# A change to a kernel

A Trainium2 kernel in raw Bass. Each change is traced through the code before it is run; then its result is given, and at the end why.

## The inputs

From the reference program:

~~~python
kernel_name = 'mk_xattn_seq_d2_seqx_r4_96d7f4'
~~~

The reference program's inputs, by name, type and shape:

~~~text
x: float32 [8, 256, 512]
ctx_2048: float32 [8, 256, 512]
L0_xattn_theta_w: float32 [128, 256]
L0_xattn_theta_b: float32 [128]
L0_xattn_phi_w: float32 [128, 256]
L0_xattn_phi_b: float32 [128]
L0_xattn_g_w: float32 [128, 256]
L0_xattn_g_b: float32 [128]
L0_xattn_w_w: float32 [256, 128]
L0_xattn_w_b: float32 [256]
L0_xattn_bn_gamma: float32 [256]
L0_xattn_bn_beta: float32 [256]
L0_xattn_bn_mean: float32 [256]
L0_xattn_bn_var: float32 [256]
L1_xattn_ln1_w: float32 [512]
L1_xattn_ln1_b: float32 [512]
L1_xattn_ln2_w: float32 [512]
L1_xattn_ln2_b: float32 [512]
L1_xattn_maa_x: float32 [512]
L1_xattn_maa_w: float32 [512]
L1_xattn_maa_k: float32 [512]
L1_xattn_maa_v: float32 [512]
L1_xattn_maa_r: float32 [512]
L1_xattn_maa_g: float32 [512]
L1_xattn_maa_w1: float32 [512, 160]
L1_xattn_maa_w2: float32 [5, 32, 512]
L1_xattn_time_decay: float32 [512]
L1_xattn_decay_w1: float32 [512, 64]
L1_xattn_decay_w2: float32 [64, 512]
L1_xattn_faaaa: float32 [32, 16, 1]
L1_xattn_Wr: float32 [512, 512]
L1_xattn_Wk: float32 [512, 512]
L1_xattn_Wv: float32 [512, 512]
L1_xattn_Wg: float32 [512, 512]
L1_xattn_Wo: float32 [512, 512]
L1_xattn_gn_w: float32 [512]
L1_xattn_gn_b: float32 [512]
L1_xattn_fmaa_k: float32 [512]
L1_xattn_fmaa_r: float32 [512]
L1_xattn_fWk: float32 [512, 512]
L1_xattn_fWr: float32 [512, 512]
L1_xattn_fWv: float32 [512, 512]
~~~

## The kernel

This version passes the check below. Parts that the changes do not touch are left out, as marked.

~~~python
from contextlib import ExitStack
import concourse.bass as bass
from concourse import mybir
from concourse.alu_op_type import AluOpType as ALU
ACT = mybir.ActivationFunctionType
F32 = mybir.dt.float32
AX = mybir.AxisListType
P = 128
EPS = 1e-5
S = 16
CHANNEL_VECTORS = ["ln1_w", "ln1_b", "ln2_w", "ln2_b", "maa_x", "maa_w", "maa_k", "maa_v", "maa_r", "maa_g",
                   "time_decay", "faaaa", "gn_w", "gn_b", "fmaa_k", "fmaa_r"]
BN_VECTORS = ["w_b", "bn_gamma", "bn_beta", "bn_mean", "bn_var"]
SQUARE = ["Wk", "Wv", "Wr", "Wg", "Wo", "fWk", "fWr", "fWv"]
def build_xattn_rwkv(nc, x_d, ctx_d, shift_d, s0_d, chan_d, bnv_d, theta_b_d, pgb_d, thetaT_d, pgT_d, ww_d,
                     maa_w1_d, maa_w2_d, dec_w1_d, low_w_d, square_d, ident_d, ones16_d, half_d, out_d):
    B, L, C = x_d.shape
    CT = C // P
    TT = L // P
    F = CT * L
    H = F // 2
    CI = P
    G = P // S
    DM, DD = 32, 64
    CHUNK = 512
    INTRA = [1, 2, 4, 8]
    LAST_OF = {1: 0, 2: 1, 4: 2, 8: 4}
    NB = P // S
    NSLOT = L // S
    MIXES = ["w", "k", "v", "r", "g"]
    SLOT_OF = {"w": 0, "k": 1, "v": 2, "r": 0, "g": 1}
    VISITS = [1, 2, 4, 8, 8]
    N_VISITS = len(VISITS)
    N_WEIGHED = [2, CT, CT, CT, CT]
    N_PRODS = [0, 2, CT, CT, CT]
    N_RED = 2 + 3 * CT
    AHEAD = [1, 2, 3]
    with ExitStack() as ctx:
        def sb(name, shape):
            return ctx.enter_context(nc.sbuf_tensor(name, shape, F32))
        def ps(name, shape):
            return ctx.enter_context(nc.psum_tensor(name, shape, F32))
        def sem(name):
            return ctx.enter_context(nc.semaphore(name))
# ... lines 45 to 54 left out
        dec_w1 = sb("dec_w1", [P, CT, DD])
        sq_w = {n: sb("sq_" + n, [P, CT, C]) for n in SQUARE}
        ident = sb("ident", [P, P + 96])
        ones16 = sb("ones16", [P, P])
# ... lines 59 to 81 left out
        dec = sb("dec", [P, L])
        xmix = sb("xmix", [P, 3, CT, L])
        W = sb("W", [P, F])
        K = sb("K", [P, F])
        RA = sb("RA", [P, F])
# ... lines 87 to 94 left out
        RP = sb("RP", [P, CT, 2, L])
# ... lines 96 to 107 left out
        CHPA = ps("CHPA", [P, 2048])
        PB = ps("PB", [P, 1024])
        PC = ps("PC", [P, 1024])
        CH, PA = CHPA[:, 0:1024], CHPA[:, 1024:2048]
        x1_rows = nc.dram_tensor("x1_rows", [B, P, TT * C], F32, kind="Internal").ap()
        ww = tmix[:].rearrange("p (t c) -> p t c", t=TT)
        wv_mean = yred[:, 0:CT * C // S]
        D = [prod[:, 2 + ct // 2, (ct % 2) * L:(ct % 2 + 1) * L] for ct in range(CT)]
        MIX_ROWS = [[(m, maa_w2, tmix), ((m + 2) % 4, maa_w2, tmix2)] for m in range(4)]
        MIX_ROWS += [[(2, low_w, tmix_g), (3, low_w, tmix_g)]]
        MIX_COL = [[0, 1, 2, 3]] * 4 + [[0, 1, 0, 1]]
        rr = xc[:].rearrange("p c t -> p (c t)")[:, 0:F]
        krow = prod[:, 0:TT]
        U = av[:].rearrange("p two (c k) -> p (two c) k", c=CT // 2)
        squares = prod[:, 0:TT]
        s0_mean = hvar[:].rearrange("p t h -> p (t h)")[:, 0:B * CT]
        def vec(name, ct):
            i = CHANNEL_VECTORS.index(name)
            return chan[:, i, ct:ct + 1]
        def cols(t):
            return t.rearrange("p (c t) -> p c t", c=CT)
# ... lines 129 to 144 left out
        dec_mm, dec2_mm, k_mm, v_mm, r_mm, g_mm = (sem(n) for n in ["dec_mm", "dec2_mm", "k_mm", "v_mm", "r_mm", "g_mm"])
        dec_ready, decay_exp, W_ready, K_ready, vT_ready, R_ready, gtanh_ready, gate_ready = (
            sem(n) for n in ["dec_ready", "decay_exp", "W_ready", "K_ready", "vT_ready", "R_ready", "gtanh_ready",
                             "gate_ready"])
# ... lines 149 to 156 left out
        hsq_ready, hvar_ready, hstd_ready, hrstd_ready, yn_ready = (
            sem(n) for n in ["hsq_ready", "hvar_ready", "hstd_ready", "hrstd_ready", "yn_ready"])
        y_turned, ya_ready, yg_ready, wo_mm, x2_ready, bn2_stat, bn2_aggr, rstd2_ready, z2_ready, z2_turned, xc_ready = (
            sem(n) for n in ["y_turned", "ya_ready", "yg_ready", "wo_mm", "x2_ready", "bn2_stat", "bn2_aggr",
                             "rstd2_ready", "z2_ready", "z2_turned", "xc_ready"])
        sxc_ready, xk2_ready, xr2_ready, fk_mm, relu_ready, kk_ready, fr_mm, sig_ready, fv_mm, ff_scaled = (
            sem(n) for n in ["sxc_ready", "xk2_ready", "xr2_ready", "fk_mm", "relu_ready", "kk_ready", "fr_mm",
# ... lines 164 to 168 left out
        def ahead(s):
            return s in AHEAD
        def layer1(s):
            if ahead(s):
                return PC, sqb, first_a[:, 0:C], first_a[:, C:C + CI], first_a[:, C + CI:C + CI + L], x_a
            return PA, zbuf, theta, att, wa, x
        def kept(s):
            if ahead(s):
                return x1_ahead, 16 * (AHEAD.index(s) + 1)
            return x1_kept, 16 * (1 + sum(1 for b in range(s) if not ahead(b)))
        def weighed(u, v):
            return sum(N_WEIGHED) * u + sum(N_WEIGHED[0:v])
        def pool_prods(u, h):
            return sum(N_PRODS) * u + sum(n for n, level in zip(N_PRODS, VISITS) if level <= h)
        def pairs(t, h, lo, n, odd):
            return t[:, lo:lo + n].rearrange("p (n two h) -> p n two h", two=2, h=h)[:, :, odd, :]
        def by_pair(ap, h):
            return ap.rearrange("p (n i j) -> p n i j", i=h, j=h)
        def part_of_visit(v, ct):
            h = VISITS[v]
            return ct * L + (v - VISITS.index(h)) * P, (P if h == 8 else L)
        def halves(t, h, odd):
            return t.rearrange("p (n two h) -> p n two h", two=2, h=h)[:, :, odd, :]
        def one_apart(t, odd):
            return t[:].rearrange("p (c n two) -> p c n two", c=CT, two=2)[:, :, :, odd]
        def sums(lo, hi):
            return CHPA[:].rearrange("p (c m) -> p c m", c=CT)[:, :, lo:hi]
        def blocks_of(t, e):
            return t.rearrange("p c (n e x) -> p c n e x", e=2, x=S)[:, :, :, e, :]
        WOFF = {2: 0, 4: F // 2, 8: F // 2 + F // 4}
        def wblocks(h):
            t = W[:] if h == 1 else wprod[:, WOFF[h]:WOFF[h] + F // h]
            return t.rearrange("p (n two) -> p n two", two=2)
        def wfactor(h, odd):
            n = F // (2 * h)
            return wblocks(h)[:, :, odd:odd + 1].to_broadcast([P, n, h])
        block = ctx.enter_context(nc.Block())
        @block.sync
        def _(sp):
            def load_ctx(s):
                if not s:
                    return
                sp.wait_ge(pg_mm, s)
                sp.dma_start(ctx_t[:], ctx_d[s].rearrange("(t p) c -> p t c", p=P)).then_inc(ctx_in, 16)
            def load_ahead_ctx(s):
                if not ahead(s):
                    return
                if s > AHEAD[0]:
                    sp.wait_ge(pg_mm, s)
                sp.dma_start(ctx_a, ctx_d[s].rearrange("(t p) c -> p t c", p=P)).then_inc(ctx_ahead, 16)
            def load_ahead_x(s):
                if not ahead(s):
                    return
                if s > AHEAD[0]:
                    sp.wait_ge(*kept(s - 1))
                sp.dma_start(x_a[:], x_d[s].rearrange("(t p) c -> p t c", p=P)).then_inc(x_ahead, 16)
            def load_x(s):
                if not s:
                    return
                if not ahead(s - 1):
                    sp.wait_ge(*kept(s - 1))
                sp.wait_ge(z1_ready, s)
                if ahead(s):
                    sp.wait_ge(*kept(s))
                    sp.dma_start(x[:].rearrange("p t c -> p (t c)"), x1_rows[s]).then_inc(x_in, 16)
                else:
                    sp.dma_start(x[:], x_d[s].rearrange("(t p) c -> p t c", p=P)).then_inc(x_in, 16)
            def keep_x1(s):
                sp.wait_ge(x1_ready, TT * (s + 1))
                rows = layer1(s)[5]
                sp.dma_start(x1_rows[s], rows[:].rearrange("p t c -> p (t c)")).then_inc(kept(s)[0], 16)
            def bring_x1(c):
                sp.wait_ge(*kept(c))
                if c:
                    sp.wait_ge(out_stored, 16 * c)
                else:
                    sp.wait_ge(*kept(AHEAD[-1]))
                sp.dma_start(x2[:].rearrange("p t c -> p (t c)"), x1_rows[c]).then_inc(x1_back, 16)
            def store(c):
                sp.wait_ge(out_ready, TT * (c + 1))
                sp.dma_start(out_d[c].rearrange("(t p) c -> p t c", p=P), x2[:]).then_inc(out_stored, 16)
            sp.dma_start(ctx_t[:], ctx_d[0].rearrange("(t p) c -> p t c", p=P)).then_inc(ctx_in, 16)
            sp.dma_start(pg_bias[:], pgb_d.partition_broadcast(P)).then_inc(w_bias, 16)
            sp.dma_start(x[:], x_d[0].rearrange("(t p) c -> p t c", p=P)).then_inc(x_in, 16)
            sp.dma_start(thetaT[:], thetaT_d.rearrange("(t p) c -> p t c", p=P)).then_inc(w_theta, 16)
            sp.dma_start(theta_b[:], theta_b_d).then_inc(w_theta, 16)
            load_ahead_ctx(AHEAD[0])
            load_ahead_x(AHEAD[0])
            for n in SQUARE:
                sp.dma_start(sq_w[n][:], square_d[SQUARE.index(n)].rearrange("(t p) c -> p t c", p=P)).then_inc(w_sq[n], 16)
            def program():
                load_ahead_ctx(2)
                keep_x1(0)
                load_ahead_ctx(3)
                keep_x1(1)
                load_ahead_x(2)
                load_x(1)
                keep_x1(2)
                load_ahead_x(3)
                keep_x1(3)
                load_x(2)
                load_x(3)
                bring_x1(0)
                load_ctx(4)
                load_x(4)
                store(0)
                bring_x1(1)
                load_ctx(5)
                keep_x1(4)
                load_x(5)
                store(1)
                bring_x1(2)
                load_ctx(6)
                keep_x1(5)
                load_x(6)
                store(2)
                bring_x1(3)
                load_ctx(7)
                keep_x1(6)
                load_x(7)
                store(3)
                bring_x1(4)
                store(4)
                bring_x1(5)
                keep_x1(7)
                store(5)
                bring_x1(6)
                store(6)
                bring_x1(7)
                store(7)
            program()
            sp.wait_ge(out_stored, 16 * B)
        @block.tensor
        def _(pe):
            def keep_warm(bank, n):
                for _ in range(n):
                    pe.matmul(bank[:, 0:L], dec[:, 0:P], dec[:], start=True, stop=True)
            def a_phi_g(s, half, *free):
                out, c_in = layer1(s)[0], ctx_a if ahead(s) else ctx_t
                if half:
                    pass
                elif ahead(s):
                    pe.wait_ge(ctx_ahead, 16 * (AHEAD.index(s) + 1))
                    if s > AHEAD[0]:
                        pe.wait_ge(x1_ready, TT * s)
                else:
                    if s == 0:
                        pe.wait_ge(const_set, 3)
                        keep_warm(CH, 4)
                    pe.wait_ge(ctx_in, kept(s)[1])
                    if s == 0:
                        pe.wait_ge(w_pg, 16)
                for f in free:
                    pe.wait_ge(*f)
                for m in [2 * half, 2 * half + 1]:
                    for kt in range(TT):
                        mm = pe.matmul(out[:, m * 256:(m + 1) * 256], c_in[:, kt, m * P:(m + 1) * P], pgT[:, kt, :],
                                       start=(kt == 0), stop=(kt == TT - 1))
                if half:
                    mm.then_inc(pg_mm, 1)
            def a_att(s, *free):
                out, pg = layer1(s)[0:2]
                pe.wait_ge(pg_ready, s + 1)
                for f in free:
                    pe.wait_ge(*f)
                for m in range(CT):
                    mm = pe.matmul(out[:, 0:CI], pg[:, m * 256 + CI:(m + 1) * 256], pg[:, m * 256:m * 256 + CI],
                                   start=(m == 0), stop=(m == CT - 1))
                mm.then_inc(att_mm, 1)
            def a_theta(s, *free):
                out, rows = layer1(s)[0], layer1(s)[5]
                if ahead(s):
                    pe.wait_ge(x_ahead, 16 * (AHEAD.index(s) + 1))
                else:
                    pe.wait_ge(x_in, 16 * (s + 1))
                pe.wait_ge(pg_ready, s + 1)
                if s == 0:
                    pe.wait_ge(w_theta, 32)
                for f in free:
                    pe.wait_ge(*f)
                for kt in range(TT):
                    mm = pe.matmul(out[:, C:2 * C], thetaT[:, kt, :], rows[:, kt, :], start=(kt == 0), stop=(kt == TT - 1))
                mm.then_inc(theta_mm, 1)
            def a_wa(s, *free):
                out, at = layer1(s)[0], layer1(s)[3]
                pe.wait_ge(att_ready, s + 1)
                for f in free:
                    pe.wait_ge(*f)
                if s == 0:
                    pe.wait_ge(wwT_ready, 1)
                pe.matmul(out[:, CI:CI + L], at[:], wwT[:], start=True, stop=True).then_inc(wa_mm, 1)
            def a_x1(s, *free):
                out, th, w = layer1(s)[0], layer1(s)[2], layer1(s)[4]
                pe.wait_ge(theta_ready, s + 1)
                for f in free:
                    pe.wait_ge(*f)
                pe.wait_ge(wa_ready, s + 1)
                for t in range(TT):
                    pe.matmul(out[:, t * C:(t + 1) * C], w[:, t * P:(t + 1) * P], th[:],
                              start=True, stop=True).then_inc(x1_mm, 1)
            def turn_rows(rows, out, signal):
                for ct in range(CT):
                    for t in range(TT):
                        mm = pe.transpose(out[:, ct * L + t * P:ct * L + (t + 1) * P],
                                          rows[:, t * C + ct * P:t * C + (ct + 1) * P], ident[:, 0:P])
                mm.then_inc(signal, 1)
            def turn_columns(columns, out, t, signal):
                for ct in range(CT):
                    mm = pe.transpose(out[:, t * C + ct * P:t * C + (ct + 1) * P],
                                      columns[:, ct * L + t * P:ct * L + (t + 1) * P], ident[:, 0:P])
                mm.then_inc(signal, 1)
            def turn_values(values, t):
                for ct in range(CT):
                    lo = 32 * ct
                    mm = pe.matmul(CH[:, t * C + ct * P:t * C + (ct + 1) * P], values[:, ct * L + t * P:ct * L + (t + 1) * P],
                                   ident[:, lo:lo + P], start=(ct == 0), stop=False, is_transpose=True, skip_group_check=True)
                return mm
            def a_turn(s, *free):
                pe.wait_ge(z1_ready, s + 1)
                for f in free:
                    pe.wait_ge(*f)
                turn_rows(zbuf, PA, z1_turned)
            def a_ranks(a):
# ... lines 392 to 405 left out
            def a_mix(a, step, *free):
                for f in free:
                    pe.wait_ge(*f)
                for ct in [0, 2, 1, 3]:
                    mm = mix_columns(PA, step, ct)
                mm.then_inc(mix_mm, 1)
            def mix_columns(out, step, ct):
                g, w2, t = MIX_ROWS[step][ct // 2]
                rows = slice(DM * g, DM * (g + 1))
                return pe.matmul(out[:, ct * L:(ct + 1) * L], w2[rows, MIX_COL[step][ct] * P:(MIX_COL[step][ct] + 1) * P],
                                 t[rows], start=True, stop=True)
            def a_first_mixes(a, *free):
                pe.wait_ge(tmix_ready, 7 * (a + 1))
                for f in free:
                    pe.wait_ge(*f)
                for lo in range(2):
                    for out, step in [(PA, 0), (PB, 1)]:
                        for ct in [lo, lo + 2]:
                            mm = mix_columns(out, step, ct)
                        if lo:
                            mm.then_inc(mix_mm, 1)
            def columns_tile(out, mt, w, rhs, signal, ready, values):
                for kt in range(CT):
                    if mt == 0:
                        pe.wait_ge(ready, values[kt])
                    mm = pe.matmul(out[:, mt * L:(mt + 1) * L], w[:, kt, mt * P:(mt + 1) * P], rhs[:, kt, :],
                                   start=(kt == 0), stop=(kt == CT - 1))
                if mt % 2:
                    mm.then_inc(signal, 1)
            def rows_part(out, t, part, w, lhs, signal):
                for kt in [2 * part, 2 * part + 1]:
                    mm = pe.matmul(out[:, t * C:(t + 1) * C], lhs[:, kt, t * P:(t + 1) * P], w[:, kt, :],
                                   start=(kt == 0), stop=(kt == CT - 1))
                if part:
                    mm.then_inc(signal, 1)
            def a_decay(a):
                pe.wait_ge(mix_scaled, 10 * a + 4)
                for kt in range(CT):
                    pe.wait_ge(mix_ready, 10 * a + 1 + kt // 2)
                    for th in range(TT):
                        mm = pe.matmul(PB[DD * th:DD * (th + 1), 0:P], dec_w1[:, kt, :], xmix[:, 0, kt, th * P:(th + 1) * P],
                                       start=(kt == 0), stop=(kt == CT - 1))
                mm.then_inc(dec_mm, 1)
            def a_decay2(a):
                pe.wait_ge(dec_ready, 4 * (a + 1))
                pe.wait_ge(tmix_ready, 7 * (a + 1))
                for ct in [0, 2, 1, 3]:
                    rows = slice(DD * (ct // 2), DD * (ct // 2 + 1))
                    mm = pe.matmul(PB[:, ct * L:(ct + 1) * L], low_w[rows, ct * P:(ct + 1) * P], dec[rows],
                                   start=True, stop=True)
                    if ct % 2:
                        mm.then_inc(dec2_mm, 1)
            def a_key(a, mt):
                if mt % 2 == 0:
                    pe.wait_ge(decay_exp, 4 * a + mt + 2)
                    if a == 0:
                        pe.wait_ge(w_sq["Wk"], 16)
                columns_tile(PB, mt, sq_w["Wk"], xmix[:, 1], k_mm, mix_ready, [10 * a + 3 + kt // 2 for kt in range(CT)])
            def a_value(a, mt):
                if mt % 2 == 0:
                    pe.wait_ge(K_ready, 2 * a + mt // 2 + 1)
                    if a == 0:
                        pe.wait_ge(wv_centred, 1)
                columns_tile(PB, mt, sq_w["Wv"], xmix[:, 2], v_mm, mix_ready, [10 * a + 5 + kt // 2 for kt in range(CT)])
            def a_receptance(a, mt):
                if mt % 2 == 0:
                    pe.wait_ge(vT_ready, 2 * a + mt // 2 + 1)
                    if a == 0:
                        pe.wait_ge(w_sq["Wr"], 16)
                columns_tile(PB, mt, sq_w["Wr"], xmix[:, 0], r_mm, mix_ready, [10 * a + 7 + kt // 2 for kt in range(CT)])
            def a_gate(a, mt):
                if mt % 2 == 0:
                    pe.wait_ge(R_ready, 2 * a + mt // 2 + 1)
                    if a == 0:
                        pe.wait_ge(w_sq["Wg"], 16)
                columns_tile(PB, mt, sq_w["Wg"], xmix[:, 1], g_mm, mix_ready, [10 * a + 9 + kt // 2 for kt in range(CT)])
            def b_visit(u, v, *free):
                if v == 0:
                    if u == 0:
                        pe.wait_ge(w_const, 32)
                    else:
                        pe.wait_ge(yn_ready, TT * u)
                    pe.wait_ge(prod_dve, 2 * (u + 1))
                else:
                    pe.wait_ge(av_ready, weighed(u, v))
                for f in free:
                    pe.wait_ge(*f)
                if v:
                    pe.wait_ge(prod_pool, sum(N_PRODS) * u + sum(N_PRODS[0:v + 1]))
                n = [L + P, L, CHUNK, CHUNK, CHUNK][v]
                for q in range(4):
                    rows = slice(32 * q, 32 * (q + 1))
                    for ct in range(CT):
                        o = 32 * ((q + ct) % 4)
                        mm = pe.matmul(CHPA[o:o + 32, ct * CHUNK:ct * CHUNK + n], ones16[rows, rows], prod[rows, ct, 0:n],
                                       start=True, stop=True)
                        if q == 3:
                            mm.then_inc(chunk_mm, 1)
            def b_turn_k(u):
                pe.wait_ge(av_ready, weighed(u + 1, 0))
                pe.wait_ge(K_up, 4 * (u + 1))
                for t in range(TT):
                    turn_columns(K, CH, t, k_turned)
            def b_turn_v(u):
                for t in range(TT):
                    pe.wait_ge(krow_ready, TT * u + t + 1)
                    turn_values(vT, t).then_inc(v_turned, 1)
            def b_sums(u, t):
                pe.wait_ge(vrow_ready, 4 * (u + 1))
                if t:
                    pe.wait_ge(U_ready, 8 * u + 4)
                for g in [0, 2, 1, 3]:
                    if g % 2:
                        pe.wait_ge(sum_begun, 4 * u + 2 * t + g // 2 + 1)
                    ne = 1 if t == 1 and g == 3 else 2
                    rows = slice(32 * g, 32 * (g + 1))
                    for ct in range(CT):
                        for q in range(4):
                            c = slice(ct * P + 32 * q, ct * P + 32 * (q + 1))
                            o = CH[32 * q:32 * (q + 1)].rearrange("p (n c k) -> p n c k", c=CT, k=32)[:, 2 * g:2 * g + ne, ct, :]
                            mm = pe.matmul(o, krow[rows, t, c], vz[rows, t, 0:ne, c], start=True, stop=True)
                    mm.then_inc(sum_mm if g % 2 else sum_begun, 1)
            def b_reads(u, t):
                if t == 0:
                    pe.wait_ge(yint_ready, len(INTRA) * (u + 1))
                    pe.wait_ge(U_ready, 8 * (u + 1))
                turn_values(yint, t)
                if t == 0:
                    pe.wait_ge(st_ready, 8 * (u + 1))
                    pe.wait_ge(st_odd, 8 * (u + 1))
                    pe.wait_ge(R_kept, 4 * (u + 1))
                for ct in range(CT):
                    for hh in range(2):
                        for q in range(4):
                            o = t * C + ct * P + hh * P // 2
                            mm = pe.matmul(CH[32 * q:32 * (q + 1), o:o + P // 2],
                                           RP[:, ct, hh, t * P + 32 * q:t * P + 32 * (q + 1)], st[:, ct, hh, 4 * t + q, :],
                                           start=False, stop=True, skip_group_check=True)
                mm.then_inc(read_mm, 1)
            def turn_rows_half(rows, t, out, signal):
                for ct in range(CT):
                    mm = pe.transpose(out[:, t * C + ct * P:t * C + (ct + 1) * P], rows[:, t * C + ct * P:t * C + (ct + 1) * P],
                                      ident[:, 0:P])
                mm.then_inc(signal, 1)
            def c_turn_y(c, t):
                pe.wait_ge(yn_ready, TT * c + t + 1)
                if c:
                    pe.wait_ge(ff_scaled, TT * (c - 1) + t + 1)
                else:
                    pe.wait_ge(x1_ready, TT * (AHEAD[-1] + 1))
                turn_rows_half(y, t, PC, y_turned)
            def c_wo(c, t, part):
                if part == 0:
                    pe.wait_ge(yg_ready, TT * c + t + 1)
                    if c == 0:
                        pe.wait_ge(wo_half, 1)
                for kt in [2 * part, 2 * part + 1]:
                    mm = pe.matmul(PC[:, t * C:(t + 1) * C], y[:, t * C + kt * P:t * C + (kt + 1) * P], sq_w["Wo"][:, kt, :],
                                   start=(kt == 0), stop=(kt == CT - 1))
                if part:
                    mm.then_inc(wo_mm, 1)
            def c_turn(c, t):
                pe.wait_ge(z2_ready, TT * c + t + 1)
                turn_rows_half(sqb, t, PC, z2_turned)
            def c_key(c, mt):
                if mt % 2 == 0:
                    if c == 0:
                        pe.wait_ge(w_sq["fWk"], 16)
                columns_tile(PC, mt, sq_w["fWk"], cols(sqb[:]), fk_mm, xk2_ready, [CT * c + kt + 1 for kt in range(CT)])
            def c_receptance(c, t, part):
                if part == 0:
                    pe.wait_ge(relu_ready, 2 * c + t + 1)
                    if c == 0:
                        pe.wait_ge(w_sq["fWr"], 16)
                pe.wait_ge(xr2_ready, CT * c + 2 * part + 2)
                rows_part(PC, t, part, sq_w["fWr"], sxc, fr_mm)
            def c_value(c, t, part):
                if part == 0:
                    pe.wait_ge(kk_ready, 2 * (c + 1))
                    pe.wait_ge(sig_ready, TT * c + t + 1)
                    if c == 0:
                        pe.wait_ge(w_sq["fWv"], 16)
                rows_part(PC, t, part, sq_w["fWv"], cols(kk[:]), fv_mm)
            def setup(s):
                if s != 0:
                    return
                pe.wait_ge(w_ident, 16)
                pe.wait_ge(ww_scaled, TT)
                for t in range(TT):
                    mm = pe.transpose(PB[:, 512 + t * P:512 + (t + 1) * P], ww[:, t, :], ident[:, 0:P])
                mm.then_inc(ww_turned, 1)
            def program():
                a_phi_g(0, 0)
                a_phi_g(0, 1)
                setup(0)
                a_phi_g(1, 0)
                a_phi_g(1, 1)
                a_theta(0)
                a_att(0)
                a_att(1)
                a_wa(0)
                a_wa(1)
                a_x1(0)
                a_theta(1)
                a_turn(0, (x1_ready, 2))
                a_x1(1)
                a_ranks(0)
                a_phi_g(2, 0)
                a_first_mixes(0, (xa_ready, 5))
                a_phi_g(2, 1)
                a_mix(0, 2, (mix_scaled, 2))
                a_decay(0)
                a_att(2)
                a_decay2(0)
                a_mix(0, 3, (mix_scaled, 6))
                a_key(0, 0)
                a_key(0, 1)
                a_key(0, 2)
                a_key(0, 3)
                a_value(0, 0)
                a_value(0, 1)
                a_mix(0, 4, (mix_scaled, 8))
                a_value(0, 2)
                a_value(0, 3)
                a_turn(1, (mix_scaled, 10))
                a_receptance(0, 0)
                a_receptance(0, 1)
                a_receptance(0, 2)
                a_receptance(0, 3)
                a_gate(0, 0)
                a_gate(0, 1)
                b_visit(0, 0, (xa_ready, 10))
                a_gate(0, 2)
                a_gate(0, 3)
                b_visit(0, 1)
                a_theta(2)
                a_ranks(1)
                a_wa(2)
                a_x1(2)
                a_first_mixes(1, (av_ready, 6))
                a_phi_g(3, 0)
                b_visit(0, 2, (mix_scaled, 12))
                a_decay(1)
                a_phi_g(3, 1)
                a_decay2(1)
                a_mix(1, 2, (av_ready, 10))
                a_key(1, 0)
                b_visit(0, 3, (mix_scaled, 16))
                a_att(3)
                a_key(1, 1)
                a_key(1, 2)
                a_wa(3)
                b_visit(0, 4)
                a_theta(3)
# ... lines 660 to 1088 left out
        def _(act):
            def a_theta(s):
                out, th = layer1(s)[0], layer1(s)[2]
                act.wait_ge(theta_mm, s + 1)
                if s == 0:
                    act.wait_ge(w_theta, 32)
                elif s != AHEAD[0]:
                    act.wait_ge(x1_mm, TT * s)
                act.activation(th[:], out[:, C:2 * C], ACT.Identity, bias=theta_b[:, 0:1]).then_inc(theta_ready, 1)
            def a_att(s):
                out, at = layer1(s)[0], layer1(s)[3]
                act.wait_ge(att_mm, s + 1)
                act.activation(at[:], out[:, 0:CI], ACT.Copy, scale=1.0 / C).then_inc(att_ready, 1)
            def a_xa(s):
                act.wait_ge(z1_turned, s + 1)
                if s:
                    act.wait_ge(mix_ready, 10 * s)
                else:
                    act.wait_ge(w_chan, 16)
                    act.wait_ge(w_shift, 16)
                act.activation(xa[:, :, 0:1], shift[:, s, 1, :].unsqueeze(2), ACT.Copy).then_inc(xa_ready, 1)
                for ct in range(CT):
                    act.activation(xa[:, ct, 1:L + 1], PA[:, ct * L:(ct + 1) * L], ACT.Identity,
                                   bias=vec("ln1_b", ct), scale=vec("ln1_w", ct)).then_inc(xa_ready, 1)
            def a_ranks(a):
                act.wait_ge(rank_mm, a + 1)
                act.activation(tmix[:], PB[:, 512:768], ACT.Tanh).then_inc(tmix_ready, 1)
                act.activation(tmix2[2 * DM:P], PB[0:2 * DM, 512:768], ACT.Tanh).then_inc(tmix_ready, 1)
                act.activation(tmix2[0:2 * DM], PB[2 * DM:P, 512:768], ACT.Tanh).then_inc(tmix_ready, 1)
                for g in [2, 3]:
                    for th in range(TT):
                        act.activation(tmix_g[DM * g:DM * (g + 1), th * P:(th + 1) * P], PB[DM * th:DM * (th + 1), 768:768 + P],
                                       ACT.Tanh).then_inc(tmix_ready, 1)
            def a_decay(a):
                act.wait_ge(dec_mm, a + 1)
                for g in range(2):
                    for th in range(TT):
                        act.activation(dec[DD * g:DD * (g + 1), th * P:(th + 1) * P], PB[DD * th:DD * (th + 1), 0:P],
                                       ACT.Tanh).then_inc(dec_ready, 1)
            def a_decay2(a):
                if a:
                    act.wait_ge(wprod_ready, 4 * (a - 1) + 1)
                    act.wait_ge(R_up, 4 * (a - 1) + 1)
                    act.wait_ge(K_up, 4 * (a - 1) + 1)
                for ct in range(CT):
                    act.wait_ge(dec2_mm, 2 * a + ct // 2 + 1)
                    act.activation(W[:, ct * L:(ct + 1) * L], PB[:, ct * L:(ct + 1) * L], ACT.Exp,
                                   bias=vec("time_decay", ct)).then_inc(decay_exp, 1)
                act.wait_ge(decay_exp, 4 * (a + 1))
                act.activation(W[:], W[:], ACT.Exp, scale=-1.0).then_inc(W_ready, 1)
            def a_key(a):
                if a:
                    act.wait_ge(k_turned, TT * a)
                for half in range(2):
                    h = slice(half * H, (half + 1) * H)
                    act.wait_ge(k_mm, 2 * a + half + 1)
                    act.activation(K[:, h], PB[:, h], ACT.Copy).then_inc(K_ready, 1)
            def a_value(a):
                if a:
                    act.wait_ge(v_turned, TT * a)
                    act.wait_ge(av_ready, weighed(a, 0))
                for half in range(2):
                    h = slice(half * H, (half + 1) * H)
                    act.wait_ge(v_mm, 2 * a + half + 1)
                    act.activation(vT[:, h], PB[:, h], ACT.Copy).then_inc(vT_ready, 1)
            def a_receptance(a):
                if a:
                    act.wait_ge(R_up, 4 * a)
                    act.wait_ge(R_kept, 4 * a)
                    act.wait_ge(prod_pool, pool_prods(a - 1, 8))
                for half in range(2):
                    h = slice(half * H, (half + 1) * H)
                    act.wait_ge(r_mm, 2 * a + half + 1)
                    act.activation(RA[:, h], PB[:, h], ACT.Copy).then_inc(R_ready, 1)
            def a_gate(a):
                if a > 1:
                    act.wait_ge(yg_ready, TT * (a - 1))
                for half in range(2):
                    h = slice(half * H, (half + 1) * H)
                    act.wait_ge(g_mm, 2 * a + half + 1)
                    act.activation(gate[:, a % 2, h], PB[:, h], ACT.Tanh, scale=0.5).then_inc(gtanh_ready, 1)
            def b_keep_r(u):
                act.wait_ge(R_up, 4 * (u + 1))
                act.wait_ge(edge_set, 3)
                if u:
                    act.wait_ge(read_mm, TT * u)
                for e in range(2):
                    for hh in range(2):
                        src, dst = slice(64 * hh, 64 * (hh + 1)), slice(64 * e, 64 * (e + 1))
                        act.activation(blocks_of(RP[dst, :, hh, :], e), blocks_of(cols(RA[src]), e), ACT.Copy).then_inc(R_kept, 1)
            def b_block_decay(u):
                act.wait_ge(wprod_ready, 4 * (u + 1))
                act.wait_ge(chunk_mm, N_VISITS * CT * (u + 1))
                act.wait_ge(edge_set, 3)
                for ct in range(CT):
                    act.activation(D[ct].rearrange("p (t n) -> p t n", t=S),
                                   wblock[:, ct, 0:NSLOT].unsqueeze(1).to_broadcast([P, S, NSLOT]),
                                   ACT.Copy).then_inc(D_ready, 1)
            def b_krow(u):
                act.wait_ge(chunk_mm, N_VISITS * CT * (u + 1))
                for t in range(TT):
                    act.wait_ge(k_turned, TT * u + t + 1)
                    act.activation(krow[:, t, :], CH[:, t * C:(t + 1) * C], ACT.Copy).then_inc(krow_ready, 1)
            def b_vrow(u):
                act.wait_ge(w_const, 32)
                if u:
                    act.wait_ge(sum_mm, 4 * u)
                for t in range(TT):
                    act.wait_ge(v_turned, TT * u + t + 1)
                    for e in range(2):
                        act.activation(vz[:, t, e, :], CH[:, t * C:(t + 1) * C], ACT.Copy,
                                       scale=half[:, e:e + 1]).then_inc(vrow_ready, 1)
            def b_first(u):
                act.wait_ge(red_ready, N_RED * (u + 1))
                act.wait_ge(s0_centred, 1)
                act.activation(U.rearrange("p c (t n) -> p c t n", n=NSLOT)[:, :, :, 0:1],
                               s0[:, u * CT:(u + 1) * CT, :].unsqueeze(3), ACT.Copy).then_inc(U_first, 1)
            def b_sums(u, t):
                act.wait_ge(red_ready, N_RED * (u + 1))
                act.wait_ge(w_const, 32)
                n = NB if t == 0 else NB - 1
                for ct in range(CT):
                    act.wait_ge(sum_mm, 4 * u + 2 * t + 2)
                    src = CH[:].rearrange("p (n c e k) -> p c e k n", c=CT, e=2, k=S)[:, ct, :, :, 0:n]
                    act.activation(U[:, ct, :].rearrange("p (k n) -> p k n", n=NSLOT)[:, :, NB * t + 1:NB * t + 1 + n],
                                   src[:, 0], ACT.Copy, scale=half[:, 0:1]).then_inc(U_half, 1)
            def b_expand(u, q, e):
                act.wait_ge(scanned, CT * (u + 1))
                act.wait_ge(edge_set, 3)
                if u:
                    act.wait_ge(read_mm, TT * u)
                src, dst, lo = slice(32 * q, 32 * (q + 1)), 64 * e + 32 * (q % 2), 32 * (q % 2)
                blocks = U[src].rearrange("p c (k n e) -> p c n e k", n=NSLOT // 2, e=2)[:, :, :, e, :]
                act.activation(st[dst:dst + 32, :, q // 2, :, lo:lo + S], blocks, ACT.Copy,
                               scale=half[src, 0:1]).then_inc(st_ready, 1)
            def b_square(u, t):
                act.wait_ge(read_mm, TT * u + t + 1)
                act.wait_ge(sum_mm, 4 * (u + 1))
                act.activation(squares[:, t, :], CH[:, t * C:(t + 1) * C], ACT.Square, scale=0.25).then_inc(hsq_ready, 1)
            def b_std(u, t):
                act.wait_ge(hvar_ready, TT * u + t + 1)
                act.activation(hvar[:, t, :], hvar[:, t, :], ACT.Sqrt, bias=eps_c[:, 0:1]).then_inc(hstd_ready, 1)
            def c_affine(c, t):
                act.wait_ge(y_turned, TT * c + t + 1)
                for ct in range(CT):
                    h = slice(t * C + ct * P, t * C + (ct + 1) * P)
                    act.activation(y[:, h], PC[:, h], ACT.Identity, bias=vec("gn_b", ct),
                                   scale=vec("gn_w", ct)).then_inc(ya_ready, 1)
            def c_xc(c, t):
                act.wait_ge(z2_turned, TT * c + t + 1)
                if c:
                    act.wait_ge(ff_scaled, TT * c)
                if t == 0:
                    act.activation(xc[:, :, 0:1], shift[:, c, 0, :].unsqueeze(2), ACT.Copy).then_inc(xc_ready, 1)
                for ct in range(CT):
                    act.activation(xc[:, ct, 1 + t * P:1 + (t + 1) * P], PC[:, t * C + ct * P:t * C + (ct + 1) * P], ACT.Identity,
                                   bias=vec("ln2_b", ct), scale=vec("ln2_w", ct)).then_inc(xc_ready, 1)
            def c_relu(c):
                if c:
                    act.wait_ge(fv_mm, TT * c)
                for half in range(2):
                    h = slice(half * H, (half + 1) * H)
                    act.wait_ge(fk_mm, 2 * c + half + 1)
                    act.activation(kk[:, h], PC[:, h], ACT.Relu).then_inc(relu_ready, 1)
                for half in range(2):
                    h = slice(half * H, (half + 1) * H)
                    act.wait_ge(relu_ready, 2 * c + half + 1)
                    act.activation(kk[:, h], kk[:, h], ACT.Square).then_inc(kk_ready, 1)
            def c_sig(c):
                act.wait_ge(xr2_ready, CT * (c + 1))
                for t in range(TT):
                    h = slice(t * C, (t + 1) * C)
                    act.wait_ge(fr_mm, TT * c + t + 1)
                    act.activation(rr[:, h], PC[:, h], ACT.Tanh, scale=0.5).then_inc(sig_ready, 1)
            def setup(s):
                if s != 0:
                    return
                act.wait_ge(w_sq["Wo"], 16)
                act.activation(sq_w["Wo"][:], sq_w["Wo"][:], ACT.Copy, scale=0.5).then_inc(wo_half, 1)
            act.dma_start(pgT[:], pgT_d.rearrange("(t p) c -> p t c", p=P)).then_inc(w_pg, 16)
            act.dma_start(bnv[:], bnv_d).then_inc(w_bn, 16)
# ... lines 1270 to 1566 left out
        def _(dve):
            def a_phi_g(s):
                out, pg = layer1(s)[0:2]
                dve.wait_ge(pg_mm, s + 1)
                if s == 0:
                    dve.wait_ge(w_bias, 16)
                elif not ahead(s):
                    dve.wait_ge(rank_mm, s)
                dve.tensor_tensor(pg[:].rearrange("p (m c) -> p m c", m=CT), out[:].rearrange("p (m c) -> p m c", m=CT),
                                  pg_bias[:].unsqueeze(1).to_broadcast([P, CT, 2 * CI]), ALU.add).then_inc(pg_ready, 1)
            def a_wa(s):
                out, w = layer1(s)[0], layer1(s)[4]
                dve.wait_ge(wa_mm, s + 1)
                dve.tensor_copy(w[:], out[:, CI:CI + L]).then_inc(wa_ready, 1)
            def a_x1(s):
                out, rows = layer1(s)[0], layer1(s)[5]
                for t in range(TT):
                    if s == 0:
                        dve.wait_ge(ww_scaled, TT + 3)
                    dve.wait_ge(x1_mm, TT * s + t + 1)
                    dve.scalar_tensor_tensor(rows[:, t, :], out[:, t * C:(t + 1) * C], bn_t[:, t:t + 1], rows[:, t, :],
                                             ALU.add, ALU.add).then_inc(x1_ready, 1)
            def a_stats(s):
                for t in range(TT):
                    if ahead(s):
                        dve.wait_ge(x_in, 16 * (s + 1))
                    else:
                        dve.wait_ge(x1_ready, TT * s + t + 1)
                    dve.bn_stats(stats[:, t, :], x[:, t, :]).then_inc(bn1_stat, 1)
                dve.wait_ge(bn1_stat, TT * (s + 1))
                for t in range(TT):
                    dve.bn_aggr(mv[:, t, :], stats[:, t, :]).then_inc(bn1_aggr, 1)
            def a_z(s):
                dve.wait_ge(rstd1_ready, s + 1)
                if ahead(s):
                    dve.wait_ge(rank_mm, s)
                for t in range(TT):
                    i = dve.tensor_scalar(zbuf[:, t * C:(t + 1) * C], x[:, t, :], mv[:, t, 0:1], rstd[:, t:t + 1],
                                          ALU.subtract, ALU.mult)
                i.then_inc(z1_ready, 1)
            def a_shift(s):
                if s == 0:
                    dve.wait_ge(w_chan, 16)
                for ct in range(CT):
                    dve.wait_ge(xa_ready, 5 * s + ct + 2)
                    dve.tensor_tensor(sx[:, ct, :], xa[:, ct, 0:L], xa[:, ct, 1:L + 1], ALU.subtract).then_inc(sx_ready, 1)
                    if ct:
                        a_shifted(s, ct - 1)
                a_shifted(s, CT - 1)
            def a_shifted(s, ct):
                dve.wait_ge(sx_ready, CT * s + ct + 1)
                dve.scalar_tensor_tensor(zbuf[:, ct * L:(ct + 1) * L], sx[:, ct, :], vec("maa_x", ct), xa[:, ct, 1:L + 1],
                                         ALU.mult, ALU.add).then_inc(xxx_ready, 1)
# ... lines 1620 to 1638 left out
            def a_gate(a):
                for half in range(2):
                    h = slice(half * H, (half + 1) * H)
                    dve.wait_ge(gtanh_ready, 2 * a + half + 1)
                    dve.scalar_tensor_tensor(gate[:, a % 2, h], gate[:, a % 2, h], 1.0, PB[:, h],
                                             ALU.add, ALU.mult).then_inc(gate_ready, 1)
            def b_prod(u):
                if u:
                    dve.wait_ge(hvar_ready, TT * u)
                dve.wait_ge(K_ready, 2 * (u + 1))
                dve.wait_ge(R_ready, 2 * (u + 1))
                for ct in range(CT):
                    i = dve.scalar_tensor_tensor(prod[:, ct, 0:L], RA[:, ct * L:(ct + 1) * L], vec("faaaa", ct),
                                                 K[:, ct * L:(ct + 1) * L], ALU.mult, ALU.mult)
                i.then_inc(prod_dve, 1)
            def b_prod1(u):
                if u:
                    dve.wait_ge(hvar_ready, TT * u)
                dve.wait_ge(K_ready, 2 * (u + 1))
                dve.wait_ge(R_ready, 2 * (u + 1))
                dve.tensor_tensor(prod[:, :, L:L + P], one_apart(RA, 1), one_apart(K, 0), ALU.mult).then_inc(prod_dve, 1)
# ... lines 1660 to 1676 left out
            def b_update_r(u, h):
                n = INTRA.index(h)
                if h == 1:
                    dve.wait_ge(prod_dve, 2 * (u + 1))
                    dve.wait_ge(W_ready, u + 1)
                else:
                    dve.wait_ge(prod_pool, pool_prods(u, h))
                    dve.wait_ge(wprod_ready, 4 * u + n)
                    dve.wait_ge(R_up, 4 * u + n)
                o = halves(RA[:], h, 1)
                dve.tensor_tensor(o, o, wfactor(h, 0), ALU.mult).then_inc(R_up, 1)
            def b_diag(u):
                dve.wait_ge(chunk_mm, N_VISITS * CT * u + CT)
                dve.wait_ge(vT_ready, 2 * (u + 1))
                if u:
                    dve.wait_ge(read_mm, TT * u)
                dve.tensor_tensor(cols(yint[:]), sums(0, L), cols(vT[:]), ALU.mult).then_inc(av_ready, 1)
                if u:
                    dve.wait_ge(yint_ready, len(INTRA) * u)
                dve.tensor_tensor(cols(yred[:]), sums(L, L + P), one_apart(vT, 0), ALU.mult).then_inc(av_ready, 1)
# ... lines 1697 to 1727 left out
            def b_add(u, h):
                if h == 1:
                    dve.wait_ge(av_ready, weighed(u, 1))
                else:
                    dve.wait_ge(red_ready, N_RED * u + 2 + CT * (LAST_OF[h] - 1))
                    dve.wait_ge(yint_ready, len(INTRA) * u + INTRA.index(h))
                o = halves(yint[:], h, 1)
                dve.tensor_tensor(o, o, yred[:].rearrange("p (n h) -> p n h", h=h), ALU.add).then_inc(yint_ready, 1)
            def b_sums(u, t):
                n = NB if t == 0 else NB - 1
                for ct in range(CT):
                    dve.wait_ge(U_half, 8 * u + 4 * t + 4)
                    src = CH[:].rearrange("p (n c e k) -> p c e k n", c=CT, e=2, k=S)[:, ct, :, :, 0:n]
                    o = U[:, ct, :].rearrange("p (k n) -> p k n", n=NSLOT)[:, :, NB * t + 1:NB * t + 1 + n]
                    dve.scalar_tensor_tensor(o, src[:, 1], half[:, 1:2], o, ALU.mult, ALU.add).then_inc(U_ready, 1)
            def b_scan(u):
                dve.wait_ge(U_first, u + 1)
                dve.wait_ge(U_ready, 8 * (u + 1))
                for ct in range(CT):
                    dve.wait_ge(D_ready, CT * u + ct + 1)
                    dve.tensor_tensor_scan(U[:, ct, :], D[ct], U[:, ct, :], 0.0, ALU.mult, ALU.add).then_inc(scanned, 1)
# ... lines 1749 to 1760 left out
            def b_norm(u, t):
                dve.wait_ge(hsq_ready, TT * u + t + 1)
                dve.tensor_reduce(hvar[:, t, :], squares[:, t, :].rearrange("p (h s) -> p h s", s=S), AX.X,
                                  ALU.add).then_inc(hvar_ready, 1)
            def b_normed(u, t):
                dve.wait_ge(hstd_ready, TT * u + t + 1)
                dve.reciprocal(hvar[:, t, :], hvar[:, t, :]).then_inc(hrstd_ready, 1)
                dve.wait_ge(hrstd_ready, TT * u + t + 1)
                if u:
                    dve.wait_ge(wo_mm, TT * u)
                else:
                    dve.wait_ge(pg_mm, AHEAD[-1] + 1)
                dve.tensor_tensor(y[:, t * C:(t + 1) * C].rearrange("p (h s) -> p h s", s=S),
                                  CH[:, t * C:(t + 1) * C].rearrange("p (h s) -> p h s", s=S),
                                  hvar[:, t, :].unsqueeze(2).to_broadcast([P, C // S, S]), ALU.mult).then_inc(yn_ready, 1)
            def c_gate(c, t):
                dve.wait_ge(ya_ready, 8 * c + 4 * (t + 1))
                dve.wait_ge(gate_ready, 2 * (c + 1))
                o = y[:, t * C:(t + 1) * C].rearrange("p (c t) -> p c t", c=CT)
                dve.tensor_tensor(o, o, cols(gate[:, c % 2])[:, :, t * P:(t + 1) * P], ALU.mult).then_inc(yg_ready, 1)
            def c_x2(c, t):
                dve.wait_ge(x1_back, 16 * (c + 1))
                dve.wait_ge(wo_mm, TT * c + t + 1)
                dve.tensor_tensor(x2[:, t, :], PC[:, t * C:(t + 1) * C], x2[:, t, :], ALU.add).then_inc(x2_ready, 1)
                dve.wait_ge(x2_ready, TT * c + t + 1)
                dve.bn_stats(stats2[:, t, :], x2[:, t, :]).then_inc(bn2_stat, 1)
                dve.wait_ge(bn2_stat, TT * c + t + 1)
                dve.bn_aggr(mv2[:, t, :], stats2[:, t, :]).then_inc(bn2_aggr, 1)
            def c_z(c, t):
                dve.wait_ge(rstd2_ready, TT * c + t + 1)
                if c:
                    dve.wait_ge(fk_mm, 2 * c)
                else:
                    dve.wait_ge(att_mm, AHEAD[-1] + 1)
                dve.tensor_scalar(sqb[:, t * C:(t + 1) * C], x2[:, t, :], mv2[:, t, 0:1], rstd2[:, t:t + 1],
                                  ALU.subtract, ALU.mult).then_inc(z2_ready, 1)
            def c_shift(c):
                dve.wait_ge(xc_ready, 9 * (c + 1))
                if c:
                    dve.wait_ge(fr_mm, TT * c)
                else:
                    dve.wait_ge(x1_mm, TT * (AHEAD[-1] + 1))
                dve.tensor_tensor(sxc[:], xc[:, :, 0:L], xc[:, :, 1:L + 1], ALU.subtract).then_inc(sxc_ready, 1)
                dve.wait_ge(sxc_ready, c + 1)
                dve.wait_ge(z2_turned, TT * (c + 1))
                for ct in range(CT):
                    dve.scalar_tensor_tensor(sqb[:, ct * L:(ct + 1) * L], sxc[:, ct, :], vec("fmaa_k", ct),
                                             xc[:, ct, 1:L + 1], ALU.mult, ALU.add).then_inc(xk2_ready, 1)
            def c_shift_r(c):
                dve.wait_ge(sxc_ready, c + 1)
                for ct in range(CT):
                    dve.scalar_tensor_tensor(sxc[:, ct, :], sxc[:, ct, :], vec("fmaa_r", ct), xc[:, ct, 1:L + 1],
                                             ALU.mult, ALU.add).then_inc(xr2_ready, 1)
            def c_out(c, t):
                h = slice(t * C, (t + 1) * C)
                dve.wait_ge(fv_mm, TT * c + t + 1)
                dve.wait_ge(sig_ready, TT * c + t + 1)
                dve.scalar_tensor_tensor(rr[:, h], rr[:, h], 1.0, PC[:, h], ALU.add, ALU.mult).then_inc(ff_scaled, 1)
                dve.wait_ge(ff_scaled, TT * c + t + 1)
                dve.scalar_tensor_tensor(x2[:, t, :], rr[:, h], 0.5, x2[:, t, :], ALU.mult,
                                         ALU.add).then_inc(out_ready, 1)
            def scale_output_weights(s):
                if s != 0:
                    return
                W_B, BETA, MEAN = 0, 2, 3
# ... lines 1826 to 1833 left out
            def turn_output_weights(s):
                if s != 0:
                    return
                dve.wait_ge(ww_turned, 1)
                dve.tensor_copy(wwT[:], PB[:, 512:512 + L]).then_inc(wwT_ready, 1)
            def centre_values(s):
                if s != 0:
                    return
                dve.wait_ge(w_sq["Wv"], 16)
                wv = sq_w["Wv"][:].rearrange("p k (h t) -> p (k h) t", t=S)
                dve.tensor_reduce(wv_mean, wv, AX.X, ALU.add).then_inc(wv_summed, 1)
                dve.wait_ge(wv_summed, 1)
# ... lines 1846 to 2334 left out
        def _(pool):
            def a_rstd(s):
                pool.wait_ge(bn1_aggr, TT * (s + 1))
                pool.tensor_tensor(mv[:, :, 1], mv[:, :, 1], eps_c[:], ALU.add).then_inc(var1_eps, 1)
                pool.wait_ge(var1_eps, s + 1)
                pool.tensor_tensor(rstd[:], mv[:, :, 1], neg_half[:], ALU.pow).then_inc(rstd1_ready, 1)
            def c_rstd(c, t):
                pool.wait_ge(bn2_aggr, TT * c + t + 1)
                pool.tensor_tensor(mv2[:, t, 1:2], mv2[:, t, 1:2], eps_c[:, t:t + 1], ALU.add).then_inc(var2_eps, 1)
                pool.wait_ge(var2_eps, TT * c + t + 1)
                pool.tensor_tensor(rstd2[:, t:t + 1], mv2[:, t, 1:2], neg_half[:, t:t + 1], ALU.pow).then_inc(rstd2_ready, 1)
            def a_mix(a, step):
                for ct in [0, 2]:
                    pool.wait_ge(mix_scaled, 10 * a + 2 * step + ct // 2 + 1)
                    m = xmix[:, SLOT_OF[MIXES[step]], ct:ct + 2]
                    pool.tensor_tensor(m, m, xa[:, ct:ct + 2, 1:L + 1], ALU.add).then_inc(mix_ready, 1)
# ... lines 2351 to 2370 left out
            def b_update_k(u, h):
                if h == 1:
                    pool.wait_ge(W_ready, u + 1)
                    pool.wait_ge(K_ready, 2 * (u + 1))
                    pool.wait_ge(prod_dve, 2 * (u + 1))
                else:
                    pool.wait_ge(wprod_ready, 4 * u + INTRA.index(h))
                    pool.wait_ge(K_up, 4 * u + INTRA.index(h))
                    pool.wait_ge(prod_pool, pool_prods(u, h))
                ke = halves(K[:], h, 0)
                pool.tensor_tensor(ke, ke, wfactor(h, 1), ALU.mult).then_inc(K_up, 1)
            GAMMA, VAR = 1, 4
# ... lines 2383 to 2522 left out
def kernel(**inputs):
# ... lines 2524 to 2526 left out
    B, L, C = inputs["x"].shape
# ... lines 2528 to 2561 left out
    for name, a in arrays.items():
        a = np.ascontiguousarray(a)
        feed["in_" + name] = a
        args.append(nc.dram_tensor("in_" + name, a.shape, mybir.dt.from_np(a.dtype), kind="ExternalInput").ap())
    args.append(nc.dram_tensor("out_x", (B, L, C), F32, kind="ExternalOutput").ap())
# ... lines 2567 to 2570 left out
~~~

## The check

Each version is built for the chip and then run in the instruction-level simulator with its race detector on. The run must end, and the outputs must be finite and agree with the reference within bounds. A version can fail by a data race, a semaphore race, a deadlock, NaN or inf, wrong values, a read of memory that it has not written, or a refusal by the build. The simulator fills memory that was never written with NaN and refuses most reads of bytes that still belong to an earlier tile.

## Change 1, to the kernel above

~~~diff
--- before.py
+++ after.py
@@ -303,6 +303,10 @@
             def keep_warm(bank, n):
                 for _ in range(n):
                     pe.matmul(bank[:, 0:L], dec[:, 0:P], dec[:], start=True, stop=True)
+            def stream_unread(bank, n):
+                w = sq_w["Wk"]
+                for _ in range(n):
+                    pe.matmul(bank[:, 0:L], w[:, 0, 0:P], w[:, 0, 0:L], start=True, stop=True)
             def a_phi_g(s, half, *free):
                 out, c_in = layer1(s)[0], ctx_a if ahead(s) else ctx_t
                 if half:
@@ -491,6 +495,7 @@
                 for f in free:
                     pe.wait_ge(*f)
                 if v:
+                    stream_unread(CH, 2)
                     pe.wait_ge(prod_pool, sum(N_PRODS) * u + sum(N_PRODS[0:v + 1]))
                 n = [L + P, L, CHUNK, CHUNK, CHUNK][v]
                 for q in range(4):
@@ -571,6 +576,9 @@
                 if mt % 2 == 0:
                     if c == 0:
                         pe.wait_ge(w_sq["fWk"], 16)
+                    if mt == 0:
+                        pe.wait_ge(xc_ready, 9 * (c + 1))
+                        stream_unread(PC, 4)
                 columns_tile(PC, mt, sq_w["fWk"], cols(sqb[:]), fk_mm, xk2_ready, [CT * c + kt + 1 for kt in range(CT)])
             def c_receptance(c, t, part):
                 if part == 0:
~~~

### Trace

1. Hunk 1 adds the helper `stream_unread(bank, n)`. It issues n matmuls into `bank[:, 0:L]`, with `sq_w["Wk"][:, 0, 0:P]` stationary and `sq_w["Wk"][:, 0, 0:L]` moving, `start=True, stop=True`, and no semaphore.
Hunk 2 puts `stream_unread(CH, 2)` into `b_visit` for v of 1 to 4, after the `av_ready` and `free` waits and before the `prod_pool` wait. It touches CHPA columns 0:256.
Hunk 3 adds, in `c_key` at mt 0, a wait `xc_ready >= 9 * (c + 1)` and then `stream_unread(PC, 4)`. It touches PC columns 0:256.

2. Operand legality. Each output is 128 partitions by 256 fp32, which is 1024 bytes, inside one 2 KiB bank (the first of CHPA, the first of PC). `sq_w["Wk"]` is `[P, CT, C]`. CHPA holds CT chunks of 512 in 2048 columns, so CT=4 and C=512. Slice 0:256 of C is in range. Both operands are fp32 in SBUF and K is 128 on both. Legal.

3. Is Wk written before the first read? The SP queue loads each SQUARE tensor with `.then_inc(w_sq[n], 16)`. In the PE program `a_key(0, 0)` executes `pe.wait_ge(w_sq["Wk"], 16)`, and it precedes `b_visit(0, 0)` and `b_visit(0, 1)`. The first stream is in `b_visit(0, 1)`, so the bytes have landed. The printed later writers of square weights touch Wo (`wo_half`) and Wv (`wv_mean` reads it, and the centring is partly left out). No printed line writes Wk again. The key uses of later sequences need it intact anyway.

4. Does the CH stream overwrite sums still being read? Take u=0. Visit 0 writes all four CHPA chunks. `b_diag` on DVE reads `sums(0, L)` and `sums(L, L + P)`, and each read increments `av_ready`. Visit 1 waits `weighed(0, 1)` = 2, so both reads are complete. Visit 2 waits 2+4=6, visit 3 waits 10 and visit 4 waits 14. For u=1, with 18 per u, visit 1 waits 20. The body of `b_weigh` is partly left out, but `N_WEIGHED` gives its count. The original visit matmuls overwrite the same columns in bank 0 behind the same waits. The only wait no longer ahead of the write is `prod_pool`, which counts Pool products. The Trainium skill (PSUM page) says GpSimd cannot touch PSUM, so Pool itself is no reader of CH. Closed by `pe.wait_ge(av_ready, weighed(u, v))`.

5. Could another CH value be live between visits of one u? `b_turn_k` waits `weighed(u + 1, 0)`, after the visits. Turned values, sums and reads follow it. Mixes write PA and PB, and layer-1 work writes PA or PC. PA is columns 1024:2048, not bank 0, and the `free` waits on `mix_scaled` still come first. Nothing live in bank 0.

6. Does `start=True` clear bits of an open group? The skill's zero region is the bank times the quadrants written. In bank 0 each following visit matmul has `start=True, stop=True`, so it overwrites. The accumulating pair `turn_values` / `b_reads` is outside the visit sequence. Values left by the stream are replaced for n = 256 or 512 columns in all four quadrants: for ct=0, o takes 0, 32, 64, 96. No residue survives in columns 0:256.

7. Row tiles: the stream uses all 128 rows, then q=0 uses rows 0-31 into bank 0 quadrant 0, with no completion wait on the stream. Is that the row-tile collision that `sum_begun` guards in `b_sums`? There the tiles use disjoint rows (g=0, then g=1) into one bank and quadrant. The measured collision is between different row tiles of one tiling mode. Here the first matmul occupies every row group, so each later tile shares its rows, and the skill has matmuls start and complete in program order. The page does not measure a full-array to 32-row pair explicitly, so a small doubt stays.

8. PC stream, c=0. `c_xc` increments `xc_ready` by 1+4 for t=0 and 4 for t=1, total 9. Each copy out of PC is among these, so waiting 9 means ACT has finished reading. For c=3 the wait is 36, the same count. DVE's `c_x2` reads precede `z2_ready`, which `c_turn` awaited. The previous `c_out` reads are covered by ACT's `ff_scaled, TT * c` before `c_xc`. Ahead-layer readers ended before `c_turn_y(0, ...)`, by `x1_ready`.

9. Can the new wait deadlock? Right after it, `columns_tile` waits `xk2_ready` for CT*c+1, and `c_shift` increments that only after `xc_ready >= 9 * (c + 1)`. The new wait asks for an event already required at the same place. The stream's results are overwritten by mt 0 with `start=(kt == 0)`, and mt 1 has not begun. No open `c_wo` or `c_value` group remains, since their consumers were awaited.

10. Weighing: no fault followed to an end. The riskiest access is the stream into CH bank 0 ahead of the `prod_pool` wait, closed by the `av_ready` wait. The full-array to row-tile adjacency is the residual risk. The forecast is a pass.

Verdict before the run: it passes the check (chance of passing: 90 in 100).

### Result

The version passed the check. It also gave the right result on a Trainium2 chip.

## Why change 1 passed

A near version failed with a data race:

~~~text
RaceCondition: Single-core race (core 0)
WRITE(dec) without proper synchronization with prior op READ(dec) which is PE instruction #1635, but this WRITE is only synchronized with PE instructions through #1633.
Prior Instruction I-2177 :  PE Matmult out=[dt.float32@CHPA_set:[[2048, 128], [1, 256]]] in=[dt.float32@dec_set:[[256, 128], [1, 256]], dt.float32@dec_set:[[256, 128], [1, 128]]] start_tensor_calc=True stop_tensor_calc=True tile_size=(128, 128) tile_position=(0, 0) 
Current Instruction I-5595 : ACT Activation wait:S[dec_mm]>=5 out=[dt.float32@dec_set:[[256, 64], [1, 128]]] in=[dt.float32@PB_set:[[1024, 64], [1, 128]], 0, 1, 0] func=ActivationFunctionType.Tanh  update:S[dec_ready]++1
~~~

From that version to this one:

~~~diff
--- before.py
+++ after.py
@@ -304,4 +304,8 @@
                 for _ in range(n):
                     pe.matmul(bank[:, 0:L], dec[:, 0:P], dec[:], start=True, stop=True)
+            def stream_unread(bank, n):
+                w = sq_w["Wk"]
+                for _ in range(n):
+                    pe.matmul(bank[:, 0:L], w[:, 0, 0:P], w[:, 0, 0:L], start=True, stop=True)
             def a_phi_g(s, half, *free):
                 out, c_in = layer1(s)[0], ctx_a if ahead(s) else ctx_t
@@ -492,5 +496,5 @@
                     pe.wait_ge(*f)
                 if v:
-                    keep_warm(CH, 2)
+                    stream_unread(CH, 2)
                     pe.wait_ge(prod_pool, sum(N_PRODS) * u + sum(N_PRODS[0:v + 1]))
                 n = [L + P, L, CHUNK, CHUNK, CHUNK][v]
@@ -575,5 +579,5 @@
                     if mt == 0:
                         pe.wait_ge(xc_ready, 9 * (c + 1))
-                        keep_warm(PC, 4)
+                        stream_unread(PC, 4)
                 columns_tile(PC, mt, sq_w["fWk"], cols(sqb[:]), fk_mm, xk2_ready, [CT * c + kt + 1 for kt in range(CT)])
             def c_receptance(c, t, part):
~~~

The easiest place to break is the source operand of the added matmuls, because they carry no semaphore. `stream_unread` reads `sq_w["Wk"]`. SP loads it once, `a_key` waits `pe.wait_ge(w_sq["Wk"], 16)` before the first streamed read, and no printed line writes it again, so no later write can race with it.

The near version called `keep_warm`, which reads `dec`. ACT rewrites `dec` for every sequence in `a_decay`, behind `act.wait_ge(dec_mm, a + 1)` alone. The message shows this at `dec_mm` >= 5, so a = 4: the wait covers PE through #1633, while the read is PE #1635, a 256-column matmul into CHPA. That fits `keep_warm(CH, 2)` in `b_visit`, likely issued after the matmul that increments `dec_mm`; that part of the PE program is left out. The PC call read `dec` too, but the message does not name it.

The kernel's own reads in `a_decay2` precede the next `dec_mm` increment on PE, and the Trainium skill says matmuls complete in program order. The old `keep_warm(CH, 4)` at s == 0 precedes every `dec_mm` increment.

The destinations hold as well: `av_ready` and `xc_ready` close the readers of CH and PC, and later `start=True` matmuls overwrite the streamed values. The deciding rule, that a write must be ordered after a prior read, comes from the message.

The trace in hindsight. The forecast was right. Step 3 decided it: load, wait, and no later printed writer of Wk. Steps 4, 8 and 9 soundly close the destinations; recounted, the `av_ready` values 2, 6, 10, 14 and 20 and the `xc_ready` counts 9 and 36 hold. Step 10 ranked the CH destination as the riskiest access, while the near run shows the source buffer was the sharper danger. Step 7 left a doubt about a full-array matmul beside 32-row tiles in one bank; the right result on the chip shows no harm in that run, though it states no general rule. Step 3 also touched the partly left-out centring of Wv, which does not bear on Wk.

To carry over. When adding filler matmuls whose results are unread and which signal nothing, check that every later writer of their source operand is ordered after them, as by a wait on the increment of a PE matmul (not of a trailing nop) issued at or after them, or choose a source that is loaded once and never rewritten.
